# A change to a kernel

A Trainium2 kernel in Tile for eight cores. Each change is traced through the code before it is run; then its result is given, and at the end why.

## The inputs

From the reference program:

~~~python
kernel_name = 'mk_conv_preact_d2_conv_nhwc1024_r4_c8eeff'
~~~

The reference program's inputs, by name, type and shape, before any split over the cores:

~~~text
x: bfloat16 [32, 16, 16, 256]
L0_conv_Wq: bfloat16 [256, 256]
L0_conv_Wk: bfloat16 [256, 256]
L0_conv_Wv: bfloat16 [256, 256]
L0_conv_bv: bfloat16 [256]
L0_conv_Wo: bfloat16 [256, 256]
L0_conv_bo: bfloat16 [256]
L0_conv_logit_scale: bfloat16 [16, 1, 1]
L0_conv_cpb_w1: bfloat16 [128, 2]
L0_conv_cpb_b1: bfloat16 [128]
L0_conv_cpb_w2: bfloat16 [16, 128]
L1_conv_w_qkv0: bfloat16 [256, 768]
L1_conv_w_out0: bfloat16 [256, 256]
L1_conv_w_qkv1: bfloat16 [256, 768]
L1_conv_w_out1: bfloat16 [256, 256]
~~~

## The kernel

This version passes the check below.

~~~python
import math
from contextlib import ExitStack
import numpy as np
import ml_dtypes
from concourse import mybir
import concourse.bass as bass
F32 = mybir.dt.float32
BF = mybir.dt.bfloat16
AF = mybir.ActivationFunctionType
ALU = mybir.AluOpType
NI = 4
SKEW = 4
def input_shard_spec():
    return {"x": (("core_a", "core_b", "hbm"), None, None, None)}
def _consts():
    p = np.arange(128)
    cols = {}
    parts = []
    n = 0
    def add(name, a):
        nonlocal n
        full = np.zeros((128, a.shape[1]), np.float32)
        full[: a.shape[0]] = a
        cols[name] = (n, a.shape[1])
        n += a.shape[1]
        parts.append(full)
    q = np.arange(128)
    w, r, c = q // 64, (q // 8) % 8, q % 8
    src = r * 16 + (8 * w + c + 4) % 16
    P1 = np.zeros((128, 128))
    P1[src, q] = 1
    add("P1", P1)
    add("ident", np.eye(128))
    add("P2", P1.T)
    ss = np.zeros((128, 2, 32))
    for ch in range(2):
        for j in range(32):
            ss[:, ch, j] = (j % 16) == ch * 8 + p // 16
    add("ss", ss.reshape(128, 64))
    bd = ((p[:, None] % 32) // 16 == np.arange(32)[None, :] // 16) / 16.0
    add("bd", bd)
    vm = np.zeros((128, 2, 256))
    for s in range(2):
        vm[:, s, :] = (((p // 16) % 2) == s)[:, None]
    add("vm", vm.reshape(128, 512))
    m = np.zeros((16, 16), np.int32)
    cnt = 0
    for hs in ((0, -8), (-8, -4), (-4, None)):
        for ws in ((0, -8), (-8, -4), (-4, None)):
            m[hs[0] : hs[1], ws[0] : ws[1]] = cnt
            cnt += 1
    m = m.reshape(2, 8, 2, 8).transpose(0, 2, 1, 3).reshape(2, 2, 64)
    wm = np.zeros((2, 64, 2, 64))
    for t in range(2):
        for ww in range(2):
            wm[ww, :, t, :] = m[t, ww][:, None] == m[t, ww][None, :]
    add("wm", wm.reshape(128, 128))
    bi = np.zeros((64, 2, 2, 128))
    hc = p // 16
    for ch in range(2):
        for par in range(2):
            for j in range(32):
                bi[j, ch, par] = (hc + ch * 8 == j % 16) & (hc % 2 == par)
        for j in range(16):
            bi[32 + j, ch, 0] = hc + ch * 8 == j
    add("bi", bi.reshape(64, 512))
    add("one2", np.ones((2, 128)))
    cb = np.concatenate(parts, 1).astype(ml_dtypes.bfloat16)
    grp = (p[:, None] // 8 == p[None, :] // 8).astype(np.float32)
    G = np.concatenate([grp / 16.0, grp / (16.0 * 128)], 1)
    v = np.arange(7, -8, -1, dtype=np.float32) / 7 * 8.0
    f = np.sign(v) * np.log2(np.abs(v) + 1.0) / 3.0
    f = np.broadcast_to(f, (128, 15))
    mk = np.zeros((128, 2))
    mk[:16, 0] = 1
    mk[16:32, 1] = 1
    cf = np.concatenate([G, f, mk], 1).astype(np.float32)
    return cb, cols, cf
def kernel(tc, ins, outs):
    nc = tc.nc
    out = outs[0]
    x = ins["x"]
    cb_np, cols, cf_np = _consts()
    cb_d = nc.inline_tensor(cb_np, name="cb_tab")
    cf_d = nc.inline_tensor(cf_np, name="cf_tab")
    with ExitStack() as es:
        const = es.enter_context(tc.sbuf_pool(name="const", bufs=1))
        big = es.enter_context(tc.sbuf_pool(name="big", bufs=1))
        wk = es.enter_context(tc.sbuf_pool(name="wk", bufs=3))
        sm = es.enter_context(tc.sbuf_pool(name="sm", bufs=8))
        ps = es.enter_context(tc.psum_pool(name="ps", bufs=4))
        pS = es.enter_context(tc.psum_pool(name="pS", bufs=1))
        nc.scalar.preload_act_table_set("natural_log_exp_and_others")
        x_sb = const.tile([128, NI, 2, 256], BF, name="x_sb")
        cb = const.tile([128, cb_np.shape[1]], BF, name="cb")
        cf = const.tile([128, cf_np.shape[1]], F32, name="cf")
        w4 = const.tile([128, 4, 2, 256], BF, name="w4")
        xf = x.rearrange("b h w c -> (h w) b c")
        def load_x(b0, b1, e1, e2, e3):
            e1.dma_start(out=x_sb[:, b0:b1, 0, :], in_=xf[64:192, b0:b1])
            e2.dma_start(out=x_sb[0:64, b0:b1, 1, :], in_=xf[192:256, b0:b1])
            e3.dma_start(out=x_sb[64:128, b0:b1, 1, :], in_=xf[0:64, b0:b1])
        def load_w(i, eng):
            nm = ["Wq", "Wk", "Wv", "Wo"][i]
            eng.dma_start(out=w4[:, i, :, :], in_=ins["L0_conv_" + nm].rearrange("(a p) i -> p a i", p=128))
        nc.gpsimd.dma_start(out=cb[:, 0:128], in_=cb_d[:, 0:128])
        load_x(0, 1, nc.sync, nc.scalar, nc.sync)
        load_w(0, nc.scalar)
        nc.sync.dma_start(out=cb[:, 128:384], in_=cb_d[:, 128:384])
        nc.sync.dma_start(out=cf[:], in_=cf_d[:, :])
        load_w(1, nc.scalar)
        load_x(1, NI, nc.sync, nc.sync, nc.sync)
        w1 = const.tile([128, 2], BF, name="w1")
        nc.gpsimd.dma_start(out=w1[:], in_=ins["L0_conv_cpb_w1"][:, :])
        b1 = const.tile([128, 1], BF, name="b1")
        nc.gpsimd.dma_start(out=b1[:], in_=ins["L0_conv_cpb_b1"].rearrange("(p o) -> p o", o=1))
        w2 = const.tile([16, 128], BF, name="w2")
        nc.gpsimd.dma_start(out=w2[:], in_=ins["L0_conv_cpb_w2"][:, :])
        ls = const.tile([16, 1], BF, name="ls")
        nc.gpsimd.dma_start(out=ls[0:16, :], in_=ins["L0_conv_logit_scale"].rearrange("h a b -> h (a b)"))
        load_w(2, nc.scalar)
        nc.sync.dma_start(out=cb[:, 384:], in_=cb_d[:, 384:])
        load_w(3, nc.sync)
        bv = const.tile([128, 2], BF, name="bv")
        nc.gpsimd.dma_start(out=bv[:], in_=ins["L0_conv_bv"].rearrange("(c p) -> p c", p=128))
        bo = const.tile([1, 256], BF, name="bo")
        nc.gpsimd.dma_start(out=bo[:], in_=ins["L0_conv_bo"].rearrange("(o c) -> o c", o=1))
        wqkv = const.tile([128, 2, 2, 768], BF, name="wqkv")
        wout = const.tile([128, 2, 2, 256], BF, name="wout")
        for i in range(2):
            nc.sync.dma_start(out=wqkv[:, i, :, :], in_=ins[f"L1_conv_w_qkv{i}"].rearrange("(k p) o -> p k o", p=128))
        for i in range(2):
            nc.sync.dma_start(out=wout[:, i, :, :], in_=ins[f"L1_conv_w_out{i}"].rearrange("(k p) o -> p k o", p=128))
        def C(name):
            o, n = cols[name]
            return cb[:, o : o + n]
        ident, P1, P2 = C("ident"), C("P1"), C("P2")
        ssm = C("ss").rearrange("p (c j) -> p c j", c=2)
        bd = C("bd")
        vm = C("vm").rearrange("p (s c) -> p s c", s=2)
        wm = C("wm").rearrange("p (t n) -> p t n", t=2)
        bi = C("bi").rearrange("p (c a n) -> p c a n", c=2, a=2)
        one2 = C("one2")
        G1, G2 = cf[:, 0:128], cf[:, 128:256]
        f15 = cf[:, 256:271]
        epsb = const.tile([128, 1], F32, name="epsb")
        nc.vector.memset(epsb[:], 1e-5)
        m8 = const.tile([128, 1], F32, name="m8")
        nc.vector.memset(m8[:], -8.0)
        lsf = const.tile([64, 1], F32, name="lsf")
        nc.vector.memset(lsf[:], 8.0 * math.log(2.0))
        wT = const.tile([128, 2, 4, 256], BF, name="wT")
        def weight_T(i):
            pt = ps.tile([128, 2, 256], BF, name="pt", tag="mm")
            for k in range(2):
                for a in range(2):
                    nc.tensor.transpose(pt[:, k, a * 128 : (a + 1) * 128], w4[:, i, a, k * 128 : (k + 1) * 128], ident)
            if i % 2:
                nc.scalar.copy(wT[:, :, i, :], pt[:])
            else:
                nc.vector.tensor_copy(wT[:, :, i, :], pt[:])
        E = const.tile([128, 4, 2, 4, 64], BF, name="E")
        def setup_E():
            w1f = const.tile([128, 3], F32, name="w1f")
            nc.gpsimd.tensor_copy(w1f[:, 0:2], w1[:])
            nc.gpsimd.tensor_copy(w1f[:, 2:3], b1[:])
            nc.vector.tensor_scalar(
                lsf[0:16, :], ls[:], math.log(100.0), 8.0 * math.log(2.0), op0=ALU.min, op1=ALU.add
            )
            pre = const.tile([128, 15, 15], F32, name="pre")
            pre2 = const.tile([128, 15, 15], F32, name="pre2")
            nc.gpsimd.tensor_scalar(
                pre[:], f15.unsqueeze(2).to_broadcast([128, 15, 15]), w1f[:, 0:1], w1f[:, 2:3], op0=ALU.mult, op1=ALU.add
            )
            nc.vector.scalar_tensor_tensor(
                pre2[:], f15.unsqueeze(1).to_broadcast([128, 15, 15]), w1f[:, 1:2], pre[:], op0=ALU.mult, op1=ALU.add
            )
            hT = const.tile([128, 8, 15, 8], BF, name="hT")
            for cn in range(8):
                (nc.gpsimd if cn % 2 else nc.vector).tensor_scalar_max(hT[:, cn], pre2[:, :, 7 - cn : 15 - cn], 0.0)
            w2p = ps.tile([128, 16], BF, name="w2p", tag="mm")
            nc.tensor.transpose(w2p[:], w2[:], ident[0:16, 0:16])
            w2T = const.tile([128, 16], BF, name="w2T")
            nc.vector.tensor_copy(w2T[:], w2p[:])
            yield
            th = const.tile([128, 16, 64], F32, name="th")
            for half in range(2):
                pb = ps.tile([128, 32, 16], F32, name="pb", tag="mm")
                for nn in range(32):
                    n = half * 32 + nn
                    rn, cn = n // 8, n % 8
                    lt = hT[:, cn, 7 - rn : 15 - rn, :].rearrange("p a b -> p (a b)")
                    for w in range(2):
                        nc.tensor.matmul(pb[w * 64 : w * 64 + 64, nn, :], lt, w2T[:], start=True, stop=True)
                for c in range(2):
                    nc.vector.tensor_scalar_max(
                        th[:].rearrange("p (g c a) n -> p c g a n", g=4, c=2)[:, c, :, :, half * 32 : half * 32 + 32],
                        pb[:].rearrange("p n (c g a) -> p c g a n", c=2, g=4)[:, c],
                        -40.0,
                    )
                yield
            thf = th[:].rearrange("p h n -> p (h n)")
            nc.scalar.activation(thf, thf, AF.Exp, scale=-1.0)
            nc.scalar.activation(thf, thf, AF.Ln, bias=1.0)
            nc.scalar.activation(thf, thf, AF.Exp, scale=-1.0)
            e0 = const.tile([128, 4, 4, 64], BF, name="e0")
            nc.scalar.activation(e0[:].rearrange("p g c n -> p (g c n)"), thf, AF.Exp, scale=16.0, bias=m8[:])
            yield
            for t in range(2):
                for g in range(4):
                    nc.vector.tensor_tensor(
                        E[:, g, t], e0[:, g], wm[:, t].unsqueeze(1).to_broadcast([128, 4, 64]), op=ALU.mult
                    )
            yield
        c2 = const.tile([2, 256], BF, name="c2")
        def setup_c():
            cp = ps.tile([1, 256], F32, name="cp", tag="mm")
            for k in range(2):
                nc.tensor.matmul(cp[:], bv[:, k : k + 1], wT[:, k, 3, :], start=(k == 0), stop=(k == 1))
            crow = const.tile([1, 256], F32, name="crow")
            nc.vector.tensor_add(crow[:], cp[:], bo[:])
            nc.vector.tensor_copy(c2[0:1, :], crow[:])
            clo = const.tile([1, 256], BF, name="clo")
            nc.vector.tensor_sub(clo[:], crow[:], c2[0:1, :])
            nc.sync.dma_start(out=c2[1:2, :], in_=clo[:])
        vaug = [const.tile([128, 2, 16, 17], BF, name=f"vaug{i}") for i in range(3)]
        for v in vaug:
            nc.gpsimd.memset(v[:], 1.0)
        every = big.tile([128, NI, 8, 512], BF, name="every")
        o_all = big.tile([128, NI, 2, 256], BF, name="o_all")
        def group_norm_T(src_tok, perm, tag):
            pt = ps.tile([128, 2, 256], BF, name="pt2", tag="mm")
            for k in range(2):
                for t in range(2):
                    nc.tensor.transpose(
                        pt[:, k, t * 128 : (t + 1) * 128], src_tok[:, t, k * 128 : (k + 1) * 128], perm
                    )
            xT = wk.tile([128, 2, 256], BF, name="xT" + tag)
            nc.vector.tensor_copy(xT[:], pt[:])
            yield
            st = sm.tile([128, 2, 2, 3], F32, name="st")
            for k in range(2):
                nc.vector.bn_stats(st[:, k].rearrange("p a b -> p (a b)"), xT[:, k, :])
            nc.vector.tensor_mul(st[:, :, :, 0], st[:, :, :, 1], st[:, :, :, 1])
            gp = ps.tile([128, 2, 2], F32, name="gp", tag="mm")
            nc.tensor.matmul(gp[:, 0], G1, st[:, :, 0, 1], start=True, stop=False)
            nc.tensor.matmul(gp[:, 0], G1, st[:, :, 1, 1], start=False, stop=True)
            nc.tensor.matmul(gp[:, 1], G1, st[:, :, 0, 0], start=True, stop=False)
            nc.tensor.matmul(gp[:, 1], G1, st[:, :, 1, 0], start=False, stop=False)
            nc.tensor.matmul(gp[:, 1], G2, st[:, :, 0, 2], start=False, stop=False)
            nc.tensor.matmul(gp[:, 1], G2, st[:, :, 1, 2], start=False, stop=True)
            yield
            mm = sm.tile([128, 2], F32, name="mm_")
            m2 = sm.tile([128, 2], F32, name="m2")
            a = sm.tile([128, 2], F32, name="a")
            nc.scalar.copy(mm[:], gp[:, 0])
            nc.scalar.square(m2[:], gp[:, 0])
            nc.vector.tensor_sub(m2[:], gp[:, 1], m2[:])
            nc.scalar.activation(m2[:], m2[:], AF.Ln, bias=epsb[:])
            nc.scalar.activation(a[:], m2[:], AF.Exp, scale=-0.5)
            xn = wk.tile([128, 2, 256], BF, name="xn" + tag)
            for k in range(2):
                nc.vector.tensor_scalar(
                    xn[:, k, :], xT[:, k, :], mm[:, k : k + 1], a[:, k : k + 1], op0=ALU.subtract, op1=ALU.mult
                )
            yield
            return xn
        def layer0(b):
            xn = yield from group_norm_T(x_sb[:, b], P1, "0")
            qk = wk.tile([128, 2, 2, 256], BF, name="qk")
            for i in range(2):
                pq = ps.tile([128, 2, 256], F32, name="pq", tag="mm")
                for mch in range(2):
                    for k in range(2):
                        nc.tensor.matmul(
                            pq[:, mch, :], wT[:, k, i, mch * 128 : (mch + 1) * 128], xn[:, k, :], start=(k == 0), stop=(k == 1)
                        )
                nc.scalar.copy(qk[:, i], pq[:])
            sq = wk.tile([128, 2, 2, 256], BF, name="sq")
            for i in range(2):
                nc.gpsimd.tensor_mul(sq[:, i], qk[:, i], qk[:, i])
            yield
            va = vaug[b % 3]
            pv = ps.tile([128, 2, 256], F32, name="pv", tag="mm")
            for t in range(2):
                for k in range(2):
                    nc.tensor.matmul(
                        pv[:, t, :], xn[:, k, t * 128 : (t + 1) * 128], wT[:, k, 2, :], start=(k == 0), stop=(k == 1)
                    )
            nc.scalar.copy(va[:, :, :, 0:16], pv[:].rearrange("p t (h e) -> p t h e", h=16))
            yield
            pss = ps.tile([64, 256], F32, name="pss", tag="mm")
            for i in range(2):
                for k in range(2):
                    nc.tensor.matmul(pss[i * 32 : i * 32 + 32, :], ssm[:, k, :], sq[:, i, k, :], start=(k == 0), stop=(k == 1))
            r = wk.tile([64, 256], BF, name="r")
            rl = wk.tile([64, 256], F32, name="rl")
            nc.vector.tensor_scalar_max(rl[:], pss[:], 1e-24)
            nc.scalar.activation(rl[:], rl[:], AF.Ln, scale=65536.0)
            nc.scalar.activation(r[:], rl[:], AF.Exp, scale=-0.5, bias=lsf[:])
            yield
            qh = wk.tile([128, 2, 2, 256], BF, name="qh")
            kh = wk.tile([128, 2, 256], BF, name="kh")
            prk = ps.tile([128, 2, 256], F32, name="prk", tag="mm")
            for c in range(2):
                nc.tensor.matmul(prk[:, c, :], bi[32:48, c, 0, :], r[32:48, :], start=True, stop=True, tile_position=(32, 0))
            nc.vector.tensor_mul(kh[:], qk[:, 1], prk[:])
            for c in range(2):
                prq = ps.tile([128, 2, 256], F32, name="prq", tag="mm")
                for a in range(2):
                    nc.tensor.matmul(prq[:, a, :], bi[0:16, c, a, :], r[0:16, :], start=True, stop=True, tile_position=(0, 0))
                nc.vector.tensor_mul(qh[:, c], qk[:, 0, c, :].unsqueeze(1).to_broadcast([128, 2, 256]), prq[:])
            yield
            S = [pS.tile([128, 2, 2, 2, 64], F32, name=f"S{g}") for g in range(4)]
            for c in range(2):
                for t in range(2):
                    for w in range(2):
                        o = t * 128 + w * 64
                        for g in range(4):
                            nc.tensor.matmul(
                                S[g][w * 64 : w * 64 + 64, t, c],
                                kh[g * 32 : g * 32 + 32, c, o : o + 64],
                                qh[g * 32 : g * 32 + 32, c, :, o : o + 64],
                                start=True,
                                stop=True,
                                tile_position=(g * 32, w * 64),
                            )
            yield
            P = wk.tile([128, 4, 2, 2, 2, 64], BF, name="P")
            for g in range(4):
                pe = wk.tile([128, 512], BF, name="pe")
                nc.scalar.activation(pe[:], S[g][:].rearrange("p t c a n -> p (t c a n)"), AF.Exp)
                nc.vector.tensor_mul(
                    P[:, g].rearrange("p t c a n -> p (t c a n)"), pe[:], E[:, g].rearrange("p t c n -> p (t c n)")
                )
            yield
            osb = wk.tile([128, 2, 256], BF, name="osb")
            for t in range(2):
                po = ps.tile([128, 16, 17], F32, name="po", tag="mm")
                for g in range(4):
                    for c in range(2):
                        for a in range(2):
                            h = c * 8 + g * 2 + a
                            for w in range(2):
                                sl = slice(w * 64, w * 64 + 64)
                                nc.tensor.matmul(
                                    po[sl, h, :],
                                    P[sl, g, t, c, a, :],
                                    va[sl, t, h, :],
                                    start=True,
                                    stop=True,
                                    tile_position=(w * 64, w * 64),
                                )
                rec = sm.tile([128, 16, 1], F32, name="rec")
                nc.vector.reciprocal(rec[:], po[:, :, 16:17])
                nc.vector.tensor_mul(
                    osb[:, t, :].rearrange("p (h e) -> p h e", h=16), po[:, :, 0:16], rec[:].to_broadcast([128, 16, 16])
                )
            yield
            pT = ps.tile([128, 2, 256], BF, name="pT", tag="mm")
            for t in range(2):
                for k in range(2):
                    nc.tensor.transpose(pT[:, k, t * 128 : (t + 1) * 128], osb[:, t, k * 128 : (k + 1) * 128], P2)
            oT = wk.tile([128, 2, 256], BF, name="oT")
            nc.vector.tensor_copy(oT[:], pT[:])
            yield
            pz = ps.tile([128, 2, 256], F32, name="pz", tag="mm")
            for t in range(2):
                nc.tensor.matmul(pz[:, t, :], ident, x_sb[:, b, t, :], start=True, stop=False)
                nc.tensor.matmul(pz[:, t, :], one2[0:2, :], c2[:], start=False, stop=False)
                for k in range(2):
                    nc.tensor.matmul(
                        pz[:, t, :], oT[:, k, t * 128 : (t + 1) * 128], wT[:, k, 3, :], start=False, stop=(k == 1)
                    )
            x1 = wk.tile([128, 2, 256], BF, name="x1")
            nc.scalar.copy(x1[:], pz[:])
            yield
            return x1
        def layer1(b, x1):
            xr = yield from group_norm_T(x1, ident, "1")
            xcl = wk.tile([128, 2, 256], BF, name="xcl")
            nc.gpsimd.tensor_copy(
                xcl[:].rearrange("p k (j i) -> p k j i", j=16), xr[:].rearrange("p k (i j) -> p k j i", j=16)
            )
            order = [(1, xr), (0, xcl)]
            qT = wk.tile([128, 2, 2, 256], BF, name="qT")
            kv = wk.tile([128, 2, 2, 512], BF, name="kv")
            ve = wk.tile([128, 2, 2, 2, 256], BF, name="ve")
            for br, xn in order:
                for t in range(2):
                    pk = ps.tile([128, 512], F32, name="pk", tag="mm")
                    for k in range(2):
                        nc.tensor.matmul(
                            pk[:], xn[:, k, t * 128 : (t + 1) * 128], wqkv[:, br, k, 256:768], start=(k == 0), stop=(k == 1)
                        )
                    nc.scalar.copy(kv[:, br, t, :], pk[:])
                    (nc.gpsimd if t else nc.vector).tensor_mul(
                        ve[:, br, t], kv[:, br, t, 256:512].unsqueeze(1).to_broadcast([128, 2, 256]), vm
                    )
                yield
                pq = ps.tile([128, 2, 256], F32, name="pq1", tag="mm")
                for mch in range(2):
                    for k in range(2):
                        nc.tensor.matmul(
                            pq[:, mch, :], wqkv[:, br, k, mch * 128 : (mch + 1) * 128], xn[:, k, :], start=(k == 0), stop=(k == 1)
                        )
                nc.scalar.copy(qT[:, br], pq[:])
                yield
            M = [pS.tile([128, 2, 2, 2, 2, 32], F32, name=f"M{g}", tag=f"S{g}") for g in range(4)]
            for br, xn in order:
                for t in range(2):
                    for c in range(2):
                        for cg in range(4):
                            co = c * 128 + cg * 32
                            for g in range(4):
                                nc.tensor.matmul(
                                    M[g][cg * 32 : cg * 32 + 32, br, t, c],
                                    kv[g * 32 : g * 32 + 32, br, t, co : co + 32],
                                    ve[g * 32 : g * 32 + 32, br, t, :, co : co + 32],
                                    start=True,
                                    stop=True,
                                    tile_position=(g * 32, cg * 32),
                                )
            yield
            Ms = wk.tile([128, 4, 2, 2, 2, 2, 32], BF, name="Ms")
            for g in range(4):
                nc.vector.tensor_mul(
                    Ms[:, g].rearrange("p b t c s e -> p (b t c s) e"),
                    M[g][:].rearrange("p b t c s e -> p (b t c s) e"),
                    bd.unsqueeze(1).to_broadcast([128, 16, 32]),
                )
            yield
            oTs = [None, None]
            for br, xn in order:
                pO = ps.tile([128, 2, 256], F32, name="pO", tag="mm")
                for g in range(4):
                    for t in range(2):
                        for s in range(2):
                            o = t * 128 + g * 32 + s * 16
                            for c in range(2):
                                for cg in range(4):
                                    sl = slice(cg * 32, cg * 32 + 32)
                                    nc.tensor.matmul(
                                        pO[sl, c, o : o + 16],
                                        Ms[sl, g, br, t, c, s, :],
                                        qT[sl, br, c, o : o + 16],
                                        start=True,
                                        stop=True,
                                        tile_position=(cg * 32, cg * 32),
                                    )
                oT = wk.tile([128, 2, 256], BF, name=f"oT1_{br}")
                if br == 0:
                    nc.scalar.copy(
                        oT[:].rearrange("p k (i j) -> p k i j", j=16), pO[:].rearrange("p k (j i) -> p k i j", j=16)
                    )
                else:
                    nc.scalar.copy(oT[:], pO[:])
                oTs[br] = oT
                yield
            py = ps.tile([128, 2, 256], F32, name="py", tag="mm")
            for t in range(2):
                nc.tensor.matmul(py[:, t, :], ident, x1[:, t, :], start=True, stop=False)
                for j, (br, k) in enumerate([(1, 0), (1, 1), (0, 0), (0, 1)]):
                    nc.tensor.matmul(
                        py[:, t, :], oTs[br][:, k, t * 128 : (t + 1) * 128], wout[:, br, k, :], start=False, stop=(j == 3)
                    )
            nc.scalar.copy(o_all[:, b], py[:])
        ov = out.rearrange("(r b) h w c -> b (h w) r c", b=NI)
        def image(b):
            x1 = yield from layer0(b)
            yield from layer1(b, x1)
            inc = cc.remote_dma_broadcast_einops(
                every[:, b], o_all[:, b].rearrange("p t c -> p (t c)"), remote_sem=cc.sems[b], repeat="R p f -> S p R f"
            )
            cc.wait_inc(cc.sems[b], inc, acquire=[every[:, b]])
            ev = every[:, b].rearrange("p r (t c) -> p t r c", t=2)
            nc.sync.dma_start(out=ov[b, 64:192], in_=ev[:, 0])
            nc.sync.dma_start(out=ov[b, 192:256], in_=ev[0:64, 1])
            nc.sync.dma_start(out=ov[b, 0:64], in_=ev[64:128, 1])
            yield
        def setup():
            for i in range(3):
                weight_T(i)
                yield
            yield from setup_E()
            weight_T(3)
            yield
            setup_c()
        with tc.collective(replica_groups=[list(range(8))], shared_outs=[every[:]], sems=NI) as cc:
            gens = [(0, setup())] + [(b * SKEW, image(b)) for b in range(NI)]
            tick = 0
            while gens:
                for st, g in list(gens):
                    if tick >= st:
                        try:
                            next(g)
                        except StopIteration:
                            gens.remove((st, g))
                tick += 1
~~~

## The check

Each version is built for the chip and then run in the instruction-level simulator with its race detector on. The run must end, and the outputs must be finite and agree with the reference within bounds. A version can fail by a data race, a semaphore race, a deadlock, NaN or inf, wrong values, a read of memory that it has not written, or a refusal by the build. The simulator fills memory that was never written with NaN and refuses most reads of bytes that still belong to an earlier tile. Tile gives a tile its slot at its first write; tiles of one tag take their slots in the order in which the code first writes them, while other ready work may be reordered; a deadlock over slots is found when the kernel is built.

## Change 1, to the kernel above

~~~diff
--- before.py
+++ after.py
@@ -9,7 +9,7 @@
 AF = mybir.ActivationFunctionType
 ALU = mybir.AluOpType
 NI = 4
-SKEW = 4
+SKEW = 2
 def input_shard_spec():
     return {"x": (("core_a", "core_b", "hbm"), None, None, None)}
 def _consts():
@@ -67,7 +67,7 @@
     add("one2", np.ones((2, 128)))
     cb = np.concatenate(parts, 1).astype(ml_dtypes.bfloat16)
     grp = (p[:, None] // 8 == p[None, :] // 8).astype(np.float32)
-    G = np.concatenate([grp / 16.0, grp / (16.0 * 128)], 1)
+    G = grp / 8.0
     v = np.arange(7, -8, -1, dtype=np.float32) / 7 * 8.0
     f = np.sign(v) * np.log2(np.abs(v) + 1.0) / 3.0
     f = np.broadcast_to(f, (128, 15))
@@ -141,14 +141,19 @@
         wm = C("wm").rearrange("p (t n) -> p t n", t=2)
         bi = C("bi").rearrange("p (c a n) -> p c a n", c=2, a=2)
         one2 = C("one2")
-        G1, G2 = cf[:, 0:128], cf[:, 128:256]
-        f15 = cf[:, 256:271]
+        G1 = cf[:, 0:128]
+        f15 = cf[:, 128:143]
         epsb = const.tile([128, 1], F32, name="epsb")
         nc.vector.memset(epsb[:], 1e-5)
         m8 = const.tile([128, 1], F32, name="m8")
         nc.vector.memset(m8[:], -8.0)
         lsf = const.tile([64, 1], F32, name="lsf")
         nc.vector.memset(lsf[:], 8.0 * math.log(2.0))
+        wz = const.tile([128, 512], BF, name="wz")
+        nc.vector.memset(wz[:], 0.0)
+        for i in range(9):
+            pw = ps.tile([128, 512], F32, name="pw", tag="mm")
+            nc.tensor.matmul(pw[:], wz[:, 0:128], wz[:], start=True, stop=True)
         wT = const.tile([128, 2, 4, 256], BF, name="wT")
         def weight_T(i):
             pt = ps.tile([128, 2, 256], BF, name="pt", tag="mm")
@@ -238,24 +243,24 @@
             xT = wk.tile([128, 2, 256], BF, name="xT" + tag)
             nc.vector.tensor_copy(xT[:], pt[:])
             yield
-            st = sm.tile([128, 2, 2, 3], F32, name="st")
+            st = sm.tile([128, 2, 6], F32, name="st")
+            ag = sm.tile([128, 2, 2], F32, name="ag")
+            sv = sm.tile([128, 2, 1], F32, name="sv")
             for k in range(2):
-                nc.vector.bn_stats(st[:, k].rearrange("p a b -> p (a b)"), xT[:, k, :])
-            nc.vector.tensor_mul(st[:, :, :, 0], st[:, :, :, 1], st[:, :, :, 1])
+                nc.vector.bn_stats(st[:, k], xT[:, k, :])
+            for k in range(2):
+                nc.vector.bn_aggr(ag[:, k], st[:, k])
+            nc.vector.tensor_mul(sv[:], ag[:, :, 0:1], ag[:, :, 0:1])
+            nc.vector.tensor_add(ag[:, :, 1:2], ag[:, :, 1:2], sv[:])
             gp = ps.tile([128, 2, 2], F32, name="gp", tag="mm")
-            nc.tensor.matmul(gp[:, 0], G1, st[:, :, 0, 1], start=True, stop=False)
-            nc.tensor.matmul(gp[:, 0], G1, st[:, :, 1, 1], start=False, stop=True)
-            nc.tensor.matmul(gp[:, 1], G1, st[:, :, 0, 0], start=True, stop=False)
-            nc.tensor.matmul(gp[:, 1], G1, st[:, :, 1, 0], start=False, stop=False)
-            nc.tensor.matmul(gp[:, 1], G2, st[:, :, 0, 2], start=False, stop=False)
-            nc.tensor.matmul(gp[:, 1], G2, st[:, :, 1, 2], start=False, stop=True)
+            nc.tensor.matmul(gp[:].rearrange("p a b -> p (a b)"), G1, ag[:].rearrange("p a b -> p (a b)"), start=True, stop=True)
             yield
             mm = sm.tile([128, 2], F32, name="mm_")
             m2 = sm.tile([128, 2], F32, name="m2")
             a = sm.tile([128, 2], F32, name="a")
-            nc.scalar.copy(mm[:], gp[:, 0])
-            nc.scalar.square(m2[:], gp[:, 0])
-            nc.vector.tensor_sub(m2[:], gp[:, 1], m2[:])
+            nc.scalar.copy(mm[:], gp[:, :, 0])
+            nc.scalar.square(m2[:], gp[:, :, 0])
+            nc.vector.tensor_sub(m2[:], gp[:, :, 1], m2[:])
             nc.scalar.activation(m2[:], m2[:], AF.Ln, bias=epsb[:])
             nc.scalar.activation(a[:], m2[:], AF.Exp, scale=-0.5)
             xn = wk.tile([128, 2, 256], BF, name="xn" + tag)
~~~

### Trace

1. The hunks in order.
 - `SKEW = 4` becomes 2: start ticks of the four image generators, hence the emission order of tiles with tags `mm`, `S0..S3` and the wk/sm tags.
 - `G` shrinks from 256 columns to 128, value `grp / 8.0`; `cf` goes from 273 to 145 columns.
 - `G1 = cf[:, 0:128]`, `f15 = cf[:, 128:143]`; `G2` goes.
 - New const tile `wz` [128, 512] BF, a memset, and nine matmuls into `pw` under tag `mm` of `ps`.
 - Group norm: `st` [128,2,6], new `ag` [128,2,2], `sv` [128,2,1]; two `bn_aggr`, a square, an add, and one matmul instead of six.
 - `mm`, `m2` read `gp[:, :, 0]` and `gp[:, :, 1]`.

2. Skew, first trips. `gens` holds setup at 0 and images at 0, 2, 4, 6. Setup yields: three for weights, then in `setup_E` one after `w2T`, two in the halves, one after `e0`, one after E, then one after `weight_T(3)`, then `setup_c` and StopIteration. Setup `next` calls therefore run as: tick 0 weight 0, tick 1 weight 1, tick 2 weight 2, tick 3 up to `w2T`, ticks 4 and 5 the halves, tick 6 `e0`, tick 7 E, tick 8 `weight_T(3)`, tick 9 `setup_c`. These ticks do not depend on SKEW.

3. Image 0 starts at tick 0 in both versions. Layer0 yields: tick 0 xT, 1 gp, 2 xn, 3 qk/sq, 4 va, 5 r, 6 qh/kh, 7 S, 8 P, 9 osb, 10 pT, 11 pz. Is E traced before its read in tick 8? E is written in tick 7. Is `c2` traced before pz at tick 11? It is written at tick 9. Is `wT[:, k, 2]` traced before pv at tick 4? Tick 2. All hold, and later images start later. Closed.

4. Slots of `S0..S3`, bufs=1. Image b takes S at tick 2b+7 and reads it at 2b+8 for P. Layer1 after pz: x1 returned at tick 2b+12, when the `next` resumes directly into group norm. Ticks: 12 xT, 13 gp, 14 xn, 15 first br pk (with xcl), 16 pq1, 17 pk, 18 pq1, 19 M, 20 Ms, 21 and 22 the pO passes, 23 py and the send. M is written at 2b+19 and read at 2b+20.

5. Conflicts: S at 7, 9, 11, 13 and read at 8, 10, 12, 14; M at 19, 21, 23, 25 and read at 20, 22, 24, 26. No S or M of one image is emitted between another's write and its last read. With bufs=1 a next writer waits for the previous reader, which is already earlier in the code. No cycle.

6. Tag `mm`, bufs=4. Could a tile live across yields wait on something later? Tiles whose reader comes in a later tick: `gp` is written in its tick and read in the next. Others, `pss`, `prk`, `prq`, `po`, `pT`, `pz`, `pq`, `pv`, `pk`, `pO`, `py`, `w2p`, `pb`, `cp`, are read before their yield. So the question is how many `mm` tiles are emitted between a `gp` and its read.

7. A `gp` of image b from tick 2b+1 (layer 0) is read at tick 2b+2, and the other generators run in between. At tick 2 setup emits `pt`; image 0 then reads its gp. At tick 3, image 1 writes gp after image 0's pq pair; at tick 4 setup emits pb, image 0 emits pv, then image 1 reads gp. A fifth `mm` tile reuses the gp slot only when gp has been released. With gp held, rotation or a free pool matters: if four or more tiles follow gp before the read, a strict ring would make the fourth wait on the gp reader, which is later in emission order.

8. Does that make a cycle? The waiting tile's matmul sits on PE; the gp readers are `nc.scalar.copy(mm...)`, `nc.scalar.square`, and the DVE `tensor_sub`. A cycle needs these readers to wait, directly or through other work, for something behind the waiting tile. Worst count, tick 2b+1 to 2b+2 for image 3: gp at tick 7, last generator in the list. Tick 8 before image 3: setup `pt` (1), image 0 P/E none, image 1 (its tick 6) `prk`, two `prq` (3), image 2 (its tick 4) pv (1). That is five tiles before image 3 reads its gp.

9. With four slots and gp in one, three others serve five tiles under a free pool: each is read before its generator's yield, so slots free themselves in order. Language facts say slots come from the free pool, and that other ready work may be reordered: image 3's ACT readers depend only on gp's matmul, and are ready once it ends, and the DVE `tensor_sub` needs besides only the square. Under a scheduler of ready work these go ahead and the fifth tile gets a slot either way. Layer 1: the gp of image 3 at tick 19, read at tick 20; before it image 0 (tick 20) Ms none, image 1 (its 18) pq1, image 2 (its 16) pq1: two. Two gps at once: image b at layer-0 tick 1 with another at layer-1 tick 13 needs a difference of 12 ticks, and the largest is 6. One gp at a time, leaving three slots. Closed.

10. wk with bufs=3. Under SKEW 2 more images live at once. Long-lived tiles: `x1`, written at 2b+11, last read at 2b+23 in py. Image 3 writes x1 at tick 17; image 0 reads its own last at tick 23. With three slots, the fourth x1 must wait for image 0's py, emitted at tick 23, six ticks later. Is that a cycle?

11. Image 3's `nc.scalar.copy(x1[:], pz[:])` waits for image 0's py matmul. Its pz holds one `mm` slot meanwhile, leaving three. Image 0 at ticks 18 to 23 needs PE, ACT, DVE and mm slots. If ACT executed in emission order, image 0's `qT` copy at tick 18 would come after the x1 copy and a deadlock would stand. But slot allocation occurs during scheduling by priority over ready work; an instruction without a slot is not placed, and other ready work goes past it. Image 0's tick-18 to 23 tiles under other tags: pq1 in `mm`, `M0..3`, `Ms`, `oT1_1`, `oT1_0`, py in `mm`.

12. Same-tag order for `mm`: image 0's tiles come after image 3's pz in the code and take the remaining three slots in order. Image 3's next `mm` tile, `pt2` at tick 18, reads x1 and cannot be first written until x1 exists. By the rule that tiles of one tag are first written in code order, every `mm` tile after image 3's `pt2` waits for it. Tick 18 order: image 0 pq1, image 1 pk pair, image 2 gp read, image 3 pt2. Then tick 19 image 0 M (own tag), tick 21 image 0 `pO` under `mm`. `pO` follows `pt2` in `mm` order; `pt2` needs x1 of image 3; that needs image 0's x1 released; that needs py, needing `oT1`, needing `pO`. This is a closed cycle.

13. Does the passing skew avoid it? At SKEW 4 image 3 writes x1 at tick 12+11 = 23, where image 0 runs first in the list and emits py in tick 23 just before. So image 0's py precedes, and three buffers suffice exactly. This agrees with SKEW 2 being short by six ticks.

14. Is any other tag short? `vaug[b % 3]`: image 3 writes at 10, image 0 reads at 9; fine. `qk`: image 3 at 9, image 0 last read at 6. `xn1`: image 3 at 20, image 0 at 18. sm, bufs 8: short-lived. `qT`, `kv`: image 3 at 21, image 0's last qT read at 22. The `qT` tile is first written by the tick-16 ACT copy, so image 3 at tick 22, after image 0 in list order; `kv` last read at 19. Only `x1` fails.

15. The remaining hunks. `bn_aggr` yields mean and variance per channel; adding mean squared gives E[x²]; `grp/8` averages eight channels, and `gp[:, k, 0/1]` matches the layout. `ag` slices are written by `bn_aggr` first. `wz` is memset before use and pw slots are merely released unread. mk columns follow f15 at 143 and are unused. No fault.

16. Forecast: the build should meet a slot cycle through tag `x1` (bufs=3) and tag `mm`, on every schedule that keeps tag order.

Verdict before the run: it deadlocks (chance of passing: 4 in 100).

### Result

The version deadlocked.

~~~text
concourse.bass_interp.DeadlockException: Deadlock detected!
Tile x1_1371 (needed by I-1372, InstTensorCopy from kernel.py::381) is waiting for a slot of tag 'x1' (without tag= or offset=, a tile's tag is its name) of pool 'wk' (bufs=3); all of that tag's slots are held by x1_1036, x1_1220, x1_854.
If the tiles on a line above must be live at the same time, raise bufs= for their tag or give some of them another tag.
Core 0, ins I-1397, InstMatmult from kernel.py::240 deadlocked waiting for instruction I-1372, InstTensorCopy from kernel.py::381 to complete in instruction I-1397
Core 0, ins I-1398, InstMatmult from kernel.py::240 deadlocked waiting for instruction I-1372, InstTensorCopy from kernel.py::381 to complete in instruction I-1398
Core 0, ins I-1398, InstMatmult from kernel.py::240 deadlocked waiting for instruction I-1397, InstMatmult from kernel.py::240 to start in instruction I-1398
Core 0, ins I-1399, InstMatmult from kernel.py::240 deadlocked waiting for instruction I-1398, InstMatmult from kernel.py::240 to start in instruction I-1399
Core 0, ins I-1400, InstMatmult from kernel.py::240 deadlocked waiting for instruction I-1399, InstMatmu
~~~

## Trying a fix

Steps 10 to 12 found this fault: x1_1371 is image 3's tile, written by I-1372, and x1_854, x1_1036 and x1_1220 fill the three slots of tag 'x1'. A repair can supply a fourth live x1; one tile per image in pool `big` does so and keeps `SKEW = 2`.

~~~diff
--- before.py
+++ after.py
@@ -378,5 +378,5 @@
                         pz[:, t, :], oT[:, k, t * 128 : (t + 1) * 128], wT[:, k, 3, :], start=False, stop=(k == 1)
                     )
-            x1 = wk.tile([128, 2, 256], BF, name="x1")
+            x1 = big.tile([128, 2, 256], BF, name=f"x1_{b}")
             nc.scalar.copy(x1[:], pz[:])
             yield
~~~

Each image's x1 has its own tag, so image 3's copy at tick 17 no longer waits for image 0's py at tick 23. Space grows from three to four tiles of 1 KiB per partition, in roughly 185 KiB of 208. The tightest remaining tag is `qT`: image 0 reads it last at tick 22, before image 3 writes in that tick. The remaining risk is the `mm` order around a held `gp`, or a fault in the statistics that the deadlock hid. Chance of passing: 88 in 100.

The patched version passed the check.

The run confirms that the x1 slots were the whole obstacle: with one x1 per image the version passes, so neither the feared `mm` order nor the new statistics hid a fault. The patch cures the fault and keeps `SKEW = 2` with all other hunks, at the price of one more 1 KiB tile per partition. The try's estimate of 185 KiB is low: the printed tile shapes add up to about 197 KiB per partition, still under 208. The patched version was not run on a chip.

## Why change 1 failed

The rule that decides the case is the check's own: tiles of one tag are first written in the order in which the code writes them. It puts the read that would free an x1 slot behind a tile that needs the new x1. Before the change, `SKEW = 4` protected the three slots, because image 0's `py` stood earlier in the code than image 3's x1.

On a chip. The build stops while the instructions are being ordered, so no program exists and nothing reaches a chip.

The trace in hindsight. The forecast was right, and step 12 decided it by setting `pO` behind `pt2`. Step 12 has one false count: "image 1 pk pair" at tick 18. Image 1 is then at its trip 16, counted from 0, which emits one `pq1`. Step 14 says "`xn1`: image 3 at 20, image 0 at 18"; `xr` is last read at trip 16, and 18 belongs to `xcl`. Step 11's list of image 0's remaining tiles leaves out `pO`, the tile on which step 12 turns, and step 12's "(own tag)" is wrong, since `M` shares the tags `S0` to `S3` with `S`. None of these alters the finding. Steps 9 and 11 rest on the check's rule that other ready work may be reordered; the patched version passes with five `mm` tiles still emitted between a `gp` and its read, so step 9's conclusion holds for this schedule. The claims of step 15 about `bn_aggr`, `G` and `wz` are borne out in the simulator, since the patched version keeps those lines.

To carry over. When a change starts generator-interleaved images closer together, compare the tick of the (bufs+1)th write of each long-lived tag with the tick of the first image's last read, and check whether that read comes later in the code. A later read is fatal only if it also waits, for example through data or through the first-write order of some tag, for work that needs the new tile.
